# A change to a kernel

A Trainium2 kernel in raw Bass. Each change is traced through the code before it is run; then its result is given, and at the end why.

## The inputs

From the reference program:

~~~python
kernel_name = 'mk_conv_seq_d2_conv_nchw128_r2_251faa'
~~~

The reference program's inputs, by name, type and shape:

~~~text
x: float32 [8, 64, 64, 64]
L0_conv_k_td: float32 [9, 64, 64]
L0_conv_k_dt: float32 [9, 64, 64]
L0_conv_k_lr: float32 [9, 64, 64]
L0_conv_k_rl: float32 [9, 64, 64]
L1_conv_w_fc1: float32 [16, 64]
L1_conv_ln1_w: float32 [16]
L1_conv_ln1_b: float32 [16]
L1_conv_w_fc2: float32 [1600, 16]
L1_conv_ln2_w: float32 [64]
L1_conv_ln2_b: float32 [64]
L1_conv_w_expand: float32 [256, 64]
L1_conv_w_shrink: float32 [64, 256]
L1_conv_grn_gamma: float32 [256]
L1_conv_grn_beta: float32 [256]
~~~

## The kernel

This version passes the check below. Parts that the changes do not touch are left out, as marked.

~~~python
import math
from contextlib import ExitStack
import concourse.bass as bass
from concourse import mybir
F32 = mybir.dt.float32
F32R = mybir.dt.float32r
BF16 = mybir.dt.bfloat16
ALU = mybir.AluOpType
ACT = mybir.ActivationFunctionType
AX = mybir.AxisListType
P = 128
B, C, H, W = 8, 64, 64, 64
TAPS = 9
REACH = 2
OFFSETS = 2 * REACH + 1
WP, HP = W // 2, H // 2
PADDED = WP + 2 * REACH
LINE = B * WP
UNROLL = 12
ROWS_A_LOAD = 4
SLOTS = 4
STAGES = 3
LOADS = H // ROWS_A_LOAD
BG = B // 2
K = 5
KD = 3
CR, CE = C // 4, 4 * C
HALVES = CE // P
EPS = 1e-6
T_GROUP = P // CR
T_GROUPS = -(-K * K // T_GROUP)
UNITS = 2 * B
ROWS = HP // 2
UCOLS = ROWS * W
CROWS = ROWS // 2
COLS = CROWS * W
SUBS = 2
STAT_COLS = UCOLS // 4 // SUBS
XW, XJ = W + K - 1, HP + 2
PE_TAPS = [(1, s) for s in range(K)]
DVE_TAPS = [("cross", 0), ("cross", 1), ("cross", 3), ("cross", 4), ("up", 0), ("up", 4), ("down", 0), ("down", 4),
            ("cross", 2)]
MIDDLE = [("down", 2), ("up", 2)]
ACT_TAPS = [MIDDLE + [("up", 1), ("down", 1)], MIDDLE[::-1] + [("up", 1), ("down", 1)]]
POOL_TAPS = [("up", 3), ("down", 3)]
def build(nc, x, k_td, k_dt, k_lr, k_rl, fc1, ln1_w, ln1_b, fc2, ln2_w, ln2_b,
          expand, shrink, gamma, beta, out):
    with ExitStack() as ctx:
        ctx.enter_context(nc.allow_non_contiguous_dma(reason="small parameters and rows of images"))
        psum = ctx.enter_context(nc.psum_tensor("psum", [P, 8, 512], F32))
        bank = [psum[:, i, :] for i in range(8)]
        def sb(name, shape, dt=F32):
            return ctx.enter_context(nc.sbuf_tensor(name, shape, dt))
        kept = dict(
# ... lines 55 to 57 left out
            centre=sb("centre", [P, 2, C]),
            line_sum=sb("line_sum", [P, B, HP]),
            pick=sb("pick", [P, 32 + 2 * SUBS - 2]),
            mean_ce=sb("mean_ce", [P, 1]),
            fc1_t=sb("fc1_t", [P, CR]),
            ln1_wb=sb("ln1_wb", [B, 2, CR]),
            fc2_t=sb("fc2_t", [P, T_GROUPS, P]),
            own_t=sb("own_t", [P, T_GROUP]),
            expand_t=sb("expand_t", [P, HALVES, P]),
            shrink_t=sb("shrink_t", [P, HALVES, C]),
            ln2=sb("ln2", [P, 2]),
            gamma=sb("gamma", [P, HALVES]),
            beta=sb("beta", [P, HALVES]),
            spread=sb("spread", [P, 4 * SUBS, P]),
        )
        scans(nc, bank, kept, x, (k_td, k_dt, k_lr, k_rl), fc1, ln1_w, ln1_b, fc2, ln2_w, ln2_b,
              expand, shrink, gamma, beta)
        block_two(nc, psum, kept, out)
def scans(nc, bank, kept, x, kernels, fc1, ln1_w, ln1_b, fc2, ln2_w, ln2_b,
          expand, shrink, gamma, beta):
    ident = kept["ident"]
    x_flat = kept["x"][:, :, :, :].rearrange("p b j w -> p b (j w)")
    by_w = x_flat.rearrange("p b (h i) -> p b h i", i=WP)
    line_ps, prep_ps = bank[0:SLOTS], bank[SLOTS:8]
    with ExitStack() as ctx:
        def sb(name, shape, dt=F32):
            return ctx.enter_context(nc.sbuf_tensor(name, shape, dt))
        def sem(name):
            return ctx.enter_context(nc.semaphore(name))
        by_h = sb("by_h", [P, B, W, HP])
        stage = sb("stage", [P, STAGES, BG, ROWS_A_LOAD, W])
        taps = sb("taps", [P, 4, OFFSETS, 2, C])
        taps_hi = sb("taps_hi", [P, 4, OFFSETS, P], F32R)
# ... lines 91 to 121 left out
        N_PARAMS = 15
# ... lines 123 to 142 left out
        def row_of(s, k):
            return k if s % 2 == 0 else k * -1 + (counts[s] - 1)
        def line_of(s, k):
            return line(s, row_of(s, k))
        block = ctx.enter_context(nc.Block())
        @block.sync
        def _(sp):
            def load(n):
                for g in range(2):
                    sp.dma_start(
                        stage[C * g:C * g + C, n % STAGES, :, :, :].rearrange("c b h w -> c b (h w)"),
                        x[BG * g:BG * g + BG, :, ROWS_A_LOAD * n:ROWS_A_LOAD * (n + 1), :]
                        .rearrange("b c h w -> c b (h w)")).then_inc(x_loaded[n % STAGES], 16)
            def load_taps(s):
                k = kernels[s].rearrange("t i o -> i t o")
                for pi in range(2):
                    for po in range(2):
                        lo = pi - po
                        d0 = 1 if lo < 0 else 0
                        n = OFFSETS - abs(lo)
                        t0 = lo + 2 * d0
                        sp.dma_start(taps[C * pi:C * pi + C, s, d0:d0 + n, po, :],
                                     k[:, t0:t0 + 2 * n - 1:2, :]).then_inc(taps_loaded[s], 16)
            load(0)
            sp.wait_ge(taps_zero, 1)
            load_taps(0)
            load(1)
            load_taps(1)
            load(2)
            for s in range(2, 4):
                load_taps(s)
            sp.dma_start(fc1_in[:, 0, :], fc1).then_inc(params, 16)
            sp.dma_start(fc1_in[:, 1, :], fc1).then_inc(params, 16)
            for h in range(2):
                sp.dma_start(fc2_in[C * h:C * h + C, :],
                             fc2.rearrange("(c t) r -> c (t r)", t=K * K)).then_inc(params, 16)
                sp.dma_start(expand_in[:, :, h, :],
                             expand.rearrange("(m o) c -> o m c", m=HALVES)).then_inc(params, 16)
                sp.dma_start(ln2[C * h:C * h + C, 0:1],
                             ln2_w.rearrange("(c a) -> c a", a=1)).then_inc(params, 16)
                sp.dma_start(ln2[C * h:C * h + C, 1:2],
                             ln2_b.rearrange("(c a) -> c a", a=1)).then_inc(params, 16)
            sp.dma_start(shrink_in[:, :], shrink).then_inc(params, 16)
            sp.dma_start(kept["gamma"][:, :], gamma.rearrange("(m o) -> o m", m=HALVES)).then_inc(params, 16)
            sp.dma_start(kept["beta"][:, :], beta.rearrange("(m o) -> o m", m=HALVES)).then_inc(params, 16)
            for i, v in enumerate((ln1_w, ln1_b)):
                sp.dma_start(kept["ln1_wb"][:, i, :],
                             v.rearrange("(a r) -> a r", a=1).to_broadcast([B, CR])).then_inc(params, 16)
            for n in range(STAGES, LOADS):
                sp.wait_ge(x_spread, 4 * (n - STAGES + 1))
                load(n)
        @block.gpsimd
        def _(pool):
            pool.memset(ident[:, :], 0.0).then_inc(ident_zero, 1)
            pool.wait_ge(ident_zero, 1)
            pool.affine_select(out=ident[:, :], in_=ident[:, :], compare_op=ALU.not_equal, fill=1.0,
                               base=0, pattern=[[-1, P]], channel_multiplier=1).then_inc(ident_ready, 1)
            pool.memset(kept["pick"][:, :], 0.0)
            pool.memset(kept["mean_ce"][:, :], 1.0 / CE)
            pool.memset(kept["centre"][:, :, :], 0.0).then_inc(consts, 1)
            own = kept["own_t"][:, :]
            pool.memset(own, 1.0).then_inc(mask_step, 1)
            pool.wait_ge(mask_step, 1)
            pool.affine_select(out=own, in_=own, compare_op=ALU.is_ge, fill=0.0, base=0,
                               pattern=[[-CR, T_GROUP]], channel_multiplier=1).then_inc(mask_step, 1)
            pool.wait_ge(mask_step, 2)
            pool.affine_select(out=own, in_=own, compare_op=ALU.is_ge, fill=0.0, base=CR - 1,
                               pattern=[[CR, T_GROUP]], channel_multiplier=-1).then_inc(mask_step, 1)
            def step(s, k, slot):
                n = first[s] + k
                x_line = line_of(s, k)
                pool.wait_ge(high_ready, n + 1)
                pool.tensor_tensor(rest[:, slot % 2, :].rearrange("p (b i) -> p b i", b=B), x_line,
                                   line_hi[:, (slot + 1) % SLOTS, :, REACH:REACH + WP].bitcast(F32),
                                   ALU.subtract).then_inc(rest_ready, 1)
            def add_line(n, last_line):
                pool.wait_ge(line_done, n)
                pool.wait_ge(summed, n - first[3])
                pool.tensor_tensor(line_sum, line_sum, last_line, ALU.add).then_inc(summed, 1)
            def step_and_sum(s, k, slot):
                step(s, k, slot)
                if not isinstance(k, int) or k > 0:
                    add_line(first[s] + k, kept_line(s, k * -1 + counts[s]))
            for s in range(3):
                run(pool, s, step)
            line_sum = kept["line_sum"][:, :, :]
            pool.wait_ge(line_done, first[3])
            pool.tensor_copy(line_sum, line(3, W - 1)).then_inc(summed, 1)
            run(pool, 3, step_and_sum)
            add_line(first[3] + counts[3], kept_line(3, 0))
        @block.scalar
        def _(act):
# ... lines 235 to 246 left out
            def turn(r, j, hp, count):
                if count is not None:
                    act.wait_ge(line_done, count)
                for p in range(2):
# ... lines 251 to 255 left out
                    src = (by_w[C * p:C * p + C, :, r, :] if isinstance(r, int) else
                           by_w[C * p:C * p + C, :, bass.ds(r, 1), :].rearrange("c b a i -> c b (a i)"))
                    act.activation(dst, src, ACT.Copy).then_inc(turned, 1)
            def split_taps(s):
                act.wait_ge(taps_loaded[s], 64)
# ... lines 261 to 274 left out
            def turn_line(i, u):
                turn(i * -UNROLL + (H - u), i * (-UNROLL // 2) + (H - u) // 2, (H - u) % 2,
                     first[1] + u - 1 + UNROLL * i)
# ... lines 278 to 308 left out
            def split_low(s):
                dve.tensor_tensor(taps_lo[:, s, :, :], taps[:, s, :, :, :].rearrange("p d o c -> p d (o c)"),
                                  taps_hi[:, s, :, :].bitcast(F32), ALU.subtract).then_inc(taps_ready, 1)
# ... lines 312 to 385 left out
        def _(pe):
            def main_product(s, k, slot):
                n = first[s] + k
                if not isinstance(n, int) or n > 0:
                    pe.wait_ge(high_ready, n)
                for d in range(OFFSETS):
                    mm = pe.matmul(line_ps[slot][:, 0:LINE], taps_hi[:, s, d, :],
                                   line_hi[:, slot, :, d:d + WP], start=(d == 0), stop=(d == OFFSETS - 1))
                mm.then_inc(main_done, 1)
            def low_products(s, k, slot):
                n = first[s] + k
                for d in range(OFFSETS):
                    pe.matmul(line_ps[slot][:, 0:LINE], taps_lo[:, s, d, :],
                              line_hi[:, slot, :, d:d + WP], start=False, stop=False,
                              skip_group_check=True)
                if not isinstance(n, int) or n > 0:
                    pe.wait_ge(low_ready, n)
                for d in range(OFFSETS):
                    mm = pe.matmul(line_ps[slot][:, 0:LINE], taps_hi[:, s, d, :],
                                   line_lo[:, slot, :, d:d + WP], start=False, stop=(d == OFFSETS - 1),
                                   skip_group_check=True)
                mm.then_inc(low_done, 1)
            def step(s, k, slot):
                main_product(s, k + 1, (slot + 1) % SLOTS)
                low_products(s, k, slot)
            def scan(s):
                main_product(s, 0, first[s] % SLOTS)
                for k in range(head[s] - 1):
                    step(s, k, (first[s] + k) % SLOTS)
                with pe.Fori(0, counts[s] // UNROLL) as i:
                    for u in range(UNROLL):
                        step(s, UNROLL * i + (head[s] - 1 + u), (first[s] + head[s] - 1 + u) % SLOTS)
                pe.wait_ge(high_ready, first[s] + counts[s])
                low_products(s, counts[s] - 1, (first[s] + counts[s] - 1) % SLOTS)
            def prepare():
                pe.wait_ge(params, 16 * N_PARAMS)
                pe.wait_ge(ident_ready, 1)
                for m in range(HALVES):
                    pe.transpose(prep_ps[0][:, m * P:(m + 1) * P],
                                 expand_in[:, m, :, :].rearrange("o a c -> o (a c)"), ident[:, :])
                for m in range(HALVES):
                    pe.transpose(prep_ps[1][:, m * C:(m + 1) * C], shrink_in[:, m * P:(m + 1) * P], ident[0:C, 0:C])
                pe.transpose(prep_ps[1][:, HALVES * C:HALVES * C + CR], fc1_in[:, :, :].rearrange("r a c -> r (a c)"),
                             ident[0:CR, 0:CR])
                for g in range(T_GROUPS):
                    n = min(P, K * K * CR - g * P)
                    mm = pe.transpose(prep_ps[2][0:n, g * P:(g + 1) * P], fc2_in[:, g * P:g * P + n], ident[:, :])
                mm.then_inc(prep_mm, 1)
            pe.wait_ge(line_zero, 1)
            pe.wait_ge(taps_ready, 1)
            scan(0)
            pe.wait_ge(taps_ready, 2)
            scan(1)
            prepare()
            pe.wait_ge(taps_ready, 3)
            pe.wait_ge(line_zero, 2)
            scan(2)
            pe.wait_ge(taps_ready, 4)
            scan(3)
def block_two(nc, psum, kept, out):
# ... lines 446 to 448 left out
    with ExitStack() as ctx:
        def sb(name, shape, dt=F32):
            return ctx.enter_context(nc.sbuf_tensor(name, shape, dt))
        def sem(name):
            return ctx.enter_context(nc.semaphore(name))
        N_DVE, N_ACT, N_POOL = len(DVE_TAPS), len(ACT_TAPS[0]), len(POOL_TAPS)
        PART_STEPS = N_ACT - 1 + N_POOL
        VAR_STEPS = 2
        WIDE = 3
        RESP_STEPS = 5
        x_hi = sb("x_hi", [P, 2, ROWS, XW], F32R)
        x_lo = sb("x_lo", [P, 2, ROWS, XW], F32R)
        dyn_hi = sb("dyn_hi", [P, 2, len(PE_TAPS), 2, C], F32R)
        dyn_lo = sb("dyn_lo", [P, 2, len(PE_TAPS), 2, C], F32R)
        crossed = sb("crossed", [P, 2, ROWS, W])
        prod = sb("prod", [P, N_ACT - 1, ROWS, W])
        own = sb("own", [P, ROWS, W])
        part = sb("part", [P, 2, ROWS, W])
        inner = sb("inner", [P, 2, ROWS, W])
        squares = sb("squares", [P, UCOLS])
        mean_sq = sb("mean_sq", [P, STAT_COLS])
        var = sb("var", [P, STAT_COLS])
        std = sb("std", [P, STAT_COLS])
        rstd = sb("rstd", [P, STAT_COLS])
        normed = sb("normed", [P, 2, COLS])
        wide = sb("wide", [P, HALVES, 2, WIDE, UCOLS])
        energy = sb("energy", [P, HALVES, 2])
        resp = sb("resp", [P, 6, HALVES])
        shrink_now = sb("shrink_now", [P, HALVES, C])
        expand_w = sb("expand_w", [P, HALVES, P])
# ... lines 479 to 513 left out
        squared = sem("squared")
        stats_done = sem("stats_done")
        mean_squared = sem("mean_squared")
        var_step = sem("var_step")
        std_ready = sem("std_ready")
        rstd_ready = sem("rstd_ready")
        wide_done = sem("wide_done")
        normed_ready = sem("normed_ready")
        exp_done = sem("exp_done")
        gelu_done = sem("gelu_done")
        energy_ready = sem("energy_ready")
        energy_summed = sem("energy_summed")
        resp_root = sem("resp_root")
        resp_step = sem("resp_step")
        resp_mean = sem("resp_mean")
        out_done = sem("out_done")
        finished = sem("finished")
        stored = sem("stored")
        SLOTS_RUN = range(-1, UNITS + 3)
        def place(u, kind, col):
            b, h = u // 2, u % 2
            dw = col - 2
            w0, w1 = max(0, -dw), min(W, W - dw)
            j0, j1 = ROWS * h, ROWS * (h + 1)
            if kind == "up":
                lo = max(j0, 1)
                return (x[:, b, lo - 1:j1 - 1, w0 + dw:w1 + dw], slice(lo - j0, ROWS), slice(w0, w1),
                        tap_all[:, col, b:b + 1])
            if kind == "down":
                hi = min(j1, HP - 1)
                return (x[:, b, j0 + 1:hi + 1, w0 + dw:w1 + dw], slice(0, hi - j0), slice(w0, w1),
                        tap_all[:, (K - 1) * K + col, b:b + 1])
            return crossed[:, h, :, w0 + dw:w1 + dw], slice(0, ROWS), slice(w0, w1), tap_cross[:, col, b:b + 1]
        block = ctx.enter_context(nc.Block())
        @block.sync
        def _(sp):
            o = out.rearrange("b c (j p) w -> b p c j w", p=2)
            def cross(u):
                b, h = u // 2, u % 2
                if u >= 2:
                    sp.wait_ge(tap_step, N_DVE * (u - 1))
                lo, hi = max(ROWS * h - 1, 0), min(ROWS * (h + 1) + 1, HP)
                sp.dma_start(crossed[0:C, h, ROWS - (ROWS * (h + 1) - 1 - lo):ROWS, :],
                             x[C:P, b, lo:ROWS * (h + 1) - 1, :]).then_inc(crossed_loaded[h], 16)
                sp.dma_start(crossed[C:P, h, 0:hi - ROWS * h - 1, :],
                             x[0:C, b, ROWS * h + 1:hi, :]).then_inc(crossed_loaded[h], 16)
            def store(u):
                b, j = u // 2, ROWS * (u % 2)
                sp.wait_ge(finished, 2 * (u + 1))
                for p in range(2):
                    sp.dma_start(o[b, p][:, j:j + ROWS, :], x[C * p:C * p + C, b, j:j + ROWS, :]).then_inc(stored, 16)
            cross(0)
            for s in SLOTS_RUN:
                if s + 2 < UNITS:
                    cross(s + 2)
                if s >= 3:
                    store(s - 3)
            sp.wait_ge(stored, 32 * UNITS)
        @block.gpsimd
        def _(pool):
            for t in (x_hi, x_lo):
                for w in (0, W + 2):
                    pool.memset(t[:, :, :, w:w + 2].bitcast(F32), 0.0)
            pool.memset(eps_col[:, :], EPS).then_inc(pads, 1)
            def split_low(u):
                pool.wait_ge(conv_done, 2 * (u - 1))
                pool.wait_ge(xhi_ready, u + 1)
                pool.tensor_tensor(x_lo[:, u % 2, :, 2:2 + W], x[:, u // 2, ROWS * (u % 2):ROWS * (u % 2 + 1), :],
                                   x_hi[:, u % 2, :, 2:2 + W].bitcast(F32), ALU.subtract).then_inc(xlo_ready, 1)
            def add_part(u, rows, cols, other):
                dst = part[:, u % 2, rows, cols]
                pool.tensor_tensor(dst, dst, other, ALU.add).then_inc(part_step, 1)
            def add_product(u, n):
                _, rows, cols, _ = place(u, *ACT_TAPS[u % 2][n])
                pool.wait_ge(prod_ready, N_ACT * u + n + 1)
                pool.wait_ge(part_step, PART_STEPS * u + n - 1)
                add_part(u, rows, cols, prod[:, n - 1, rows, cols])
            def own_tap(u, n):
                src, rows, cols, weight = place(u, *POOL_TAPS[n])
                step = PART_STEPS * u + N_ACT - 1 + n
                pool.wait_ge(part_step, step)
                pool.tensor_scalar(own[:, rows, cols], src, weight, None, ALU.mult).then_inc(own_step, 1)
                pool.wait_ge(own_step, N_POOL * u + n + 1)
                add_part(u, rows, cols, own[:, rows, cols])
            def add_inner(u):
                pool.wait_ge(part_step, PART_STEPS * (u + 1))
                pool.wait_ge(tap_step, N_DVE * (u + 1))
                dst = inner[:, u % 2, :, :]
                pool.tensor_tensor(dst, dst, part[:, u % 2, :, :], ALU.add).then_inc(inner_ready, 1)
            pool.wait_ge(taps_known, 1)
            for u in range(UNITS):
                for n in range(1, N_ACT):
                    add_product(u, n)
                if u + 2 < UNITS:
                    split_low(u + 2)
                for n in range(N_POOL):
                    own_tap(u, n)
                add_inner(u)
        @block.scalar
        def _(act):
            def split_high(u):
                if u >= 2:
                    act.wait_ge(conv_done, 2 * (u - 1))
                act.activation(x_hi[:, u % 2, :, 2:2 + W], x[:, u // 2, ROWS * (u % 2):ROWS * (u % 2 + 1), :],
                               ACT.Copy).then_inc(xhi_ready, 1)
            def product(u, n):
                src, rows, cols, weight = place(u, *ACT_TAPS[u % 2][n])
                if n == 0:
                    if u >= 2:
                        act.wait_ge(inner_ready, u - 1)
                    dst = part[:, u % 2, rows, cols]
                else:
                    if u >= 1:
                        act.wait_ge(part_step, PART_STEPS * (u - 1) + n)
                    dst = prod[:, n - 1, rows, cols]
                act.activation(dst, src, ACT.Copy, scale=weight).then_inc(prod_ready, 1)
            def square(u):
                act.wait_ge(inner_ready, u + 1)
                if u > 0:
                    act.wait_ge(stats_done, u)
                if u > 1:
                    act.wait_ge(energy_ready, 2 * (u - 1))
                act.activation(squares[:, :], inner[:, u % 2, :, :].rearrange("p j w -> p (j w)"),
                               ACT.Square).then_inc(squared, 1)
            def square_mean(u):
                act.wait_ge(stats_done, u + 1)
                act.activation(mean_sq[:, :], stat_ps[:, 0:STAT_COLS], ACT.Square).then_inc(mean_squared, 1)
            def root(u):
                act.wait_ge(var_step, VAR_STEPS * (u + 1))
                if u > 0:
                    act.wait_ge(rstd_ready, u)
                act.activation(std[:, :], var[:, :], ACT.Sqrt, bias=eps_col[:, :]).then_inc(std_ready, 1)
            def root_energy(b):
                act.wait_ge(energy_summed, b + 1)
                if b > 0:
                    act.wait_ge(resp_step, RESP_STEPS * b)
                act.activation(resp[:, 1, :], resp[:, 0, :], ACT.Sqrt).then_inc(resp_root, 1)
            def gelu(u, c, m):
                act.wait_ge(exp_done, 2 * (2 * u + c) + m + 1)
                if m == 0 and u >= WIDE:
                    act.wait_ge(out_done, 2 * (u - WIDE) + c + 1)
                act.activation(wide[:, m, :, u % WIDE, c * COLS:(c + 1) * COLS], exp_ps[:, :, :],
                               ACT.Gelu, bias=expand_bias[:, m:m + 1]).then_inc(gelu_done, 1)
            def add_squares(u, m):
                b, h = u // 2, u % 2
                act.wait_ge(gelu_done, 4 * (u + 1))
                if h == 0 and b > 0:
                    act.wait_ge(energy_summed, b)
                if u + m > 0:
                    act.wait_ge(energy_ready, 2 * u + m)
                if m == 0 and u + 1 < UNITS:
                    act.wait_ge(stats_done, u + 2)
                act.activation(squares[:, :].bitcast(BF16).rearrange("p (a n) -> p a n", a=2),
                               wide[:, m, :, u % WIDE, :], ACT.Square,
                               accum_out=energy[:, m, h:h + 1]).then_inc(energy_ready, 1)
            split_high(0)
            split_high(1)
            act.wait_ge(weights_mm, 1)
            act.activation(expand_w[:, :, :], exp_ps[:, 0, 0:HALVES * P].rearrange("p (m o) -> p m o", m=HALVES), ACT.Copy)
            act.activation(expand_bias[:, :], exp_ps[:, 1, 0:HALVES], ACT.Copy)
            act.activation(out_bias[:, :], exp_ps[:, 1, HALVES:HALVES + 1], ACT.Copy).then_inc(weights_ready, 1)
            act.wait_ge(pads, 1)
            act.wait_ge(hid_var, 1)
            act.activation(hid_stat[:, 2:3], hid_stat[:, 1:2], ACT.Sqrt, bias=eps_col[0:B, :],
                           scale=1.0 / CR).then_inc(hid_sd, 1)
            act.wait_ge(taps_known, 1)
            for s in SLOTS_RUN:
                w, v = s - 1, s - 3
                def products(lo, hi):
                    if s + 1 < UNITS:
                        for n in range(lo, min(hi, N_ACT)):
                            product(s + 1, n)
                if w in range(UNITS):
                    square(w)
                if 2 <= s + 2 < UNITS:
                    split_high(s + 2)
                products(0, 1)
                if w in range(UNITS):
                    square_mean(w)
                    root(w)
                if w - 1 in range(UNITS):
                    add_squares(w - 1, 0)
                    add_squares(w - 1, 1)
                if v >= 0 and v % 2 == 0:
                    root_energy(v // 2)
                for i in range(4):
                    if w in range(UNITS):
                        gelu(w, i // 2, i % 2)
                    products(i + 1, i + 2)
        @block.vector
        def _(dve):
            n_chain = [0]
            def link(ins):
                n_chain[0] += 1
                ins.then_inc(chain, 1)
                dve.wait_ge(chain, n_chain[0])
            def split_low(u):
                dve.wait_ge(xhi_ready, u + 1)
                dve.tensor_tensor(x_lo[:, u, :, 2:2 + W], x[:, 0, ROWS * u:ROWS * (u + 1), :],
                                  x_hi[:, u, :, 2:2 + W].bitcast(F32), ALU.subtract).then_inc(xlo_first, 1)
            def make_dyn(b):
                shape = [P, 2 * len(PE_TAPS), C]
                diagonal = kept["ident_half"][:, :].rearrange("p (a c) -> p a c", a=1).to_broadcast(shape)
                if b >= 2:
                    dve.wait_ge(conv_done, 4 * (b - 1))
                for t, full in ((tap_hi, dyn_hi), (tap_lo, dyn_lo)):
                    t = t[:, b, :, :].bitcast(F32).rearrange("p t (o a) -> p (t o) a", a=1).to_broadcast(shape)
                    last = dve.tensor_tensor(full[:, b % 2, :, :, :].rearrange("p t o c -> p (t o) c"),
                                             diagonal, t, ALU.mult)
                last.then_inc(dyn_ready, 1)
            def take_tap(u, i):
                src, rows, cols, weight = place(u, *DVE_TAPS[i])
                if i == 0:
                    dve.wait_ge(conv_done, 2 * (u + 1))
                    dve.wait_ge(crossed_loaded[u % 2], 32 * (u // 2 + 1))
                else:
                    dve.wait_ge(tap_step, N_DVE * u + i)
                if i == N_DVE - 1 and u >= 2:
                    dve.wait_ge(normed_ready, 2 * (u - 1))
                here = acc[:, u % 2, rows, cols]
                dst = inner[:, u % 2, :, :] if i == N_DVE - 1 else here
                dve.scalar_tensor_tensor(out=dst, in0=src, scalar=weight, in1=here, op0=ALU.mult,
                                         op1=ALU.add).then_inc(tap_step, 1)
            def make_var(u):
                dve.wait_ge(mean_squared, u + 1)
                if u > 0:
                    dve.wait_ge(std_ready, u)
                squares_mean = stat_ps[:, STAT_COLS:2 * STAT_COLS]
                dve.tensor_tensor(var[:, :], squares_mean, mean_sq[:, :], ALU.subtract).then_inc(var_step, 1)
                dve.wait_ge(var_step, VAR_STEPS * u + 1)
                dve.scalar_tensor_tensor(out=var[:, :], in0=var[:, :], scalar=0.0, in1=squares_mean, op0=ALU.max,
                                         op1=ALU.min).then_inc(var_step, 1)
            def make_rstd(u):
                dve.wait_ge(std_ready, u + 1)
                if u > 0:
                    dve.wait_ge(wide_done, 2 * u)
                dve.reciprocal(rstd[:, :], std[:, :]).then_inc(rstd_ready, 1)
            def norm(u, c):
                k = 2 * u + c
                dve.wait_ge(wide_done, k + 1)
                if k >= 2:
                    dve.wait_ge(exp_done, 2 * k - 2)
                dve.tensor_tensor(normed[:, c, :],
                                  inner[:, u % 2, c * CROWS:(c + 1) * CROWS, :].rearrange("p j w -> p (j w)"),
                                  stat_ps[:, :], ALU.mult).then_inc(normed_ready, 1)
            def sum_energy(b):
                dve.wait_ge(energy_ready, 4 * (b + 1))
                dve.tensor_reduce(resp[:, 0, :], energy[:, :, :], AX.X, ALU.add).then_inc(energy_summed, 1)
            def respond(b):
                n = RESP_STEPS * b
                dve.wait_ge(resp_mean, b + 1)
                dve.tensor_scalar(resp[:, 2, 0:1], out_ps[:, 0:1], EPS, None, ALU.add).then_inc(resp_step, 1)
                dve.wait_ge(resp_step, n + 1)
                dve.reciprocal(resp[:, 3, 0:1], resp[:, 2, 0:1]).then_inc(resp_step, 1)
                dve.wait_ge(resp_step, n + 2)
                dve.scalar_tensor_tensor(out=resp[:, 4, :], in0=resp[:, 1, :], scalar=resp[:, 3, 0:1],
                                         in1=kept["gamma"][:, :], op0=ALU.mult, op1=ALU.mult).then_inc(resp_step, 1)
                dve.wait_ge(resp_step, n + 3)
                dve.tensor_scalar(resp[:, 5, :], resp[:, 4, :], 1.0, None, ALU.add).then_inc(resp_step, 1)
                dve.wait_ge(resp_step, n + 4)
                shape = [P, HALVES, C]
                dve.tensor_tensor(shrink_now[:, :, :], kept["shrink_t"][:, :, :],
                                  resp[:, 5, :].rearrange("p (m a) -> p m a", a=1).to_broadcast(shape),
                                  ALU.mult).then_inc(resp_step, 1)
            def finish(u, c):
                k = 2 * u + c
                b, j = u // 2, ROWS * (u % 2) + CROWS * c
                dve.wait_ge(out_done, k + 1)
                here = x[:, b, j:j + CROWS, :].rearrange("p j w -> p (j w)")
                dve.scalar_tensor_tensor(out=here, in0=out_ps[:, :], scalar=out_bias[:, :], in1=here,
                                         op0=ALU.add, op1=ALU.add).then_inc(finished, 1)
            dve.tensor_reduce(pooled[:, :], kept["line_sum"][:, :, :], AX.X, ALU.add).then_inc(pooled_ready, 1)
            dve.memset(crossed[0:C, 0, 0, :], 0.0)
            link(dve.memset(crossed[C:P, 1, ROWS - 1, :], 0.0))
            dve.wait_ge(pool_mm, 1)
            link(dve.tensor_reduce(hid_stat[:, 0:1], out_ps[0:B, 0:CR], AX.X, ALU.add))
# ... lines 790 to 794 left out
            dve.wait_ge(hid_sd, 1)
            link(dve.reciprocal(hid_stat[:, 3:4], hid_stat[:, 2:3]))
            link(dve.scalar_tensor_tensor(out=hid[:, 2, :], in0=hid[:, 0, :], scalar=hid_stat[:, 3:4],
                                          in1=kept["ln1_wb"][:, 0, :], op0=ALU.mult, op1=ALU.mult))
# ... lines 799 to 818 left out
            link(dve.tensor_tensor(tap_lo[:, :, :, :], tap[:, :, :, :], tap_hi[:, :, :, :].bitcast(F32), ALU.subtract))
            make_dyn(0)
            dve.tensor_copy(tap_cross[0:C, :, :], tap_all[0:C, K:2 * K, :])
            link(dve.tensor_copy(tap_cross[C:P, :, :], tap_all[C:P, 3 * K:4 * K, :]))
            dve.sem_inc(taps_known, 1)
            for s in SLOTS_RUN:
                w, v = s - 1, s - 3
                responds = v >= 0 and v % 2 == 0
                taken = [0]
                def take(n):
                    if s in range(UNITS):
                        for i in range(taken[0], min(taken[0] + n, N_DVE)):
                            take_tap(s, i)
                    taken[0] += n
                take(2)
                if w in range(UNITS):
                    make_var(w)
                take(2)
                if w in range(UNITS):
                    make_rstd(w)
                if responds:
                    sum_energy(v // 2)
                if s % 2 == 0 and (s + 2) // 2 < B:
                    make_dyn((s + 2) // 2)
                take(1)
                if w in range(UNITS):
                    norm(w, 0)
                if responds:
                    respond(v // 2)
                take(1)
                if v >= 0:
                    finish(v, 0)
                take(1)
                if w in range(UNITS):
                    norm(w, 1)
                take(1)
                if v >= 0:
                    finish(v, 1)
                take(N_DVE)
        @block.tensor
        def _(pe):
            for m in range(HALVES):
                pe.matmul(exp_ps[:, 0, m * P:(m + 1) * P], kept["centre"][:, :, :].rearrange("p o c -> p (o c)"),
                          kept["expand_t"][:, m, :], start=True, stop=True)
            for m in range(HALVES):
                pe.matmul(exp_ps[:, 1, m:m + 1], kept["expand_t"][0:C, m, :], kept["ln2"][0:C, 1:2], start=True, stop=True)
            for hp in range(2):
                for m in range(HALVES):
# ... lines 867 to 869 left out
            pe.wait_ge(pooled_ready, 1)
            pe.matmul(out_ps[0:B, 0:CR], pooled[:, :], kept["fc1_t"][:, :], start=True, stop=True).then_inc(pool_mm, 1)
            pe.wait_ge(hid_ready, 1)
            pe.matmul(out_ps[:, 2 * CR:2 * CR + B],
                      hid_each[:, :, :].rearrange("b t r -> b (t r)"),
                      kept["ident"][0:B, 0:B], start=True, stop=True).then_inc(pool_mm, 1)
            pe.wait_ge(own_ready, 1)
            for g in range(T_GROUPS):
                n = min(T_GROUP, K * K - T_GROUP * g)
                mm = pe.matmul(stat_ps[:, g * T_GROUP * B:(g * T_GROUP + n) * B], kept["fc2_t"][0:n * CR, g, :],
                               hid_own[0:n * CR, 0:n, :].rearrange("k t b -> k (t b)"), start=True, stop=True)
            mm.then_inc(pool_mm, 1)
            PIECES = 3
            def convolve(u, piece):
                b = u // 2
                c, piece = divmod(piece, PIECES)
                if piece == 0 and c == 0:
                    if u >= 2:
                        pe.wait_ge(tap_step, N_DVE * (u - 1))
                        pe.wait_ge(xlo_ready, u - 1)
                    else:
                        pe.wait_ge(pads, 1)
                        pe.wait_ge(xlo_first, u + 1)
                    if u % 2 == 0:
                        pe.wait_ge(dyn_ready, b + 1)
                products = [(n, part) for n in range(len(PE_TAPS)) for part in range(3)]
                per = len(products) // PIECES
                for n, part in products[per * piece:per * (piece + 1)]:
                    _, col = PE_TAPS[n]
                    weight, image = ((dyn_hi, x_hi), (dyn_hi, x_lo), (dyn_lo, x_hi))[part]
                    mm = pe.matmul(conv_ps[:, 2 * (u % 2) + c, :], weight[:, b % 2, n, :, :].rearrange("p o c -> p (o c)"),
                                   image[:, u % 2, CROWS * c:CROWS * (c + 1), col:col + W],
                                   start=((n, part) == products[0]), stop=((n, part) == products[-1]))
                if piece == PIECES - 1:
                    mm.then_inc(conv_done, 1)
            def statistics(u):
                pe.wait_ge(squared, u + 1)
                if u > 0:
                    pe.wait_ge(normed_ready, 2 * u)
                flat = inner[:, u % 2, :, :].rearrange("p j w -> p (j w)")
                for n, image in enumerate((flat, squares)):
                    for k in range(SUBS):
                        for g in range(4):
                            at = (g * SUBS + k) * STAT_COLS
                            mm = pe.matmul(stat_ps[32 * g:32 * g + 32, n * STAT_COLS:(n + 1) * STAT_COLS],
                                           kept["pick"][:, 2 * (SUBS - 1 - k):2 * (SUBS - 1 - k) + 32],
                                           image[:, at:at + STAT_COLS], start=(k == 0), stop=(k == SUBS - 1))
                mm.then_inc(stats_done, 1)
            def widen(u, c):
                pe.wait_ge(rstd_ready, u + 1)
                if c > 0:
                    pe.wait_ge(normed_ready, 2 * u + c)
                per = 2 * SUBS
                for g in range(per):
                    mm = pe.matmul(stat_ps[:, g * STAT_COLS:(g + 1) * STAT_COLS], kept["spread"][:, per * c + g, :],
                                   rstd[:, :], start=True, stop=True)
                mm.then_inc(wide_done, 1)
            def expand(u, c, m):
                e = 2 * (2 * u + c) + m
                if m == 0:
                    pe.wait_ge(normed_ready, 2 * u + c + 1)
                if e > 0:
                    pe.wait_ge(gelu_done, e)
                else:
                    pe.wait_ge(weights_ready, 1)
                for hp in range(2):
                    half = slice(C * hp, C * hp + C)
                    mm = pe.matmul(exp_ps[:, hp, :], expand_w[half, m, :], normed[half, c, :], start=True, stop=True)
                mm.then_inc(exp_done, 1)
            def respond(b):
                pe.wait_ge(resp_root, b + 1)
                if b > 0:
                    pe.wait_ge(finished, 4 * b)
                for m in range(HALVES):
                    mm = pe.matmul(out_ps[:, 0:1], kept["mean_ce"][:, :].to_broadcast([P, P]), resp[:, 1, m:m + 1],
                                   start=(m == 0), stop=(m == HALVES - 1))
                mm.then_inc(resp_mean, 1)
            def shrink(u, c):
                k = 2 * u + c
                b, q = k // 4, k % 4
                if q == 0:
                    pe.wait_ge(resp_step, RESP_STEPS * (b + 1))
                else:
                    pe.wait_ge(finished, k)
                for m in range(HALVES):
                    for hp in range(2):
                        mm = pe.matmul(out_ps[C * hp:C * hp + C, :], shrink_now[:, m, :],
                                       wide[:, m, hp, u % WIDE, c * COLS:(c + 1) * COLS],
                                       start=(m == 0), stop=(m == HALVES - 1))
                mm.then_inc(out_done, 1)
            for s in SLOTS_RUN:
                u, w, v = s + 1, s - 1, s - 3
                def conv(piece):
                    if u < UNITS:
                        convolve(u, piece)
                def at_w(stage, *which):
                    if w in range(UNITS):
                        stage(w, *which)
                def at_v(stage, *which):
                    if v >= 0:
                        stage(v, *which)
                conv(0)
                at_w(statistics)
                conv(1)
                conv(2)
                conv(3)
                if v >= 0 and v % 2 == 0:
                    respond(v // 2)
                at_w(widen, 0)
                at_v(shrink, 0)
                at_w(expand, 0, 0)
                at_w(widen, 1)
                conv(4)
                at_w(expand, 0, 1)
                at_v(shrink, 1)
                at_w(expand, 1, 0)
                conv(5)
                at_w(expand, 1, 1)
_INS = ['x', 'L0_conv_k_td', 'L0_conv_k_dt', 'L0_conv_k_lr', 'L0_conv_k_rl', 'L1_conv_w_fc1', 'L1_conv_ln1_w',
        'L1_conv_ln1_b', 'L1_conv_w_fc2', 'L1_conv_ln2_w', 'L1_conv_ln2_b', 'L1_conv_w_expand',
        'L1_conv_w_shrink', 'L1_conv_grn_gamma', 'L1_conv_grn_beta']
_OUT = ((8, 64, 64, 64), 'float32')
def kernel(**inputs):
    import numpy as _np
# ... lines 994 to 998 left out
    for name in _INS:
        a = _np.ascontiguousarray(inputs[name])
        arrays[f"in_{name}_dram"] = a
        args.append(nc.dram_tensor(f"in_{name}_dram", a.shape, _mybir.dt.from_np(a.dtype), kind="ExternalInput").ap())
    shape, dtype = _OUT
    args.append(nc.dram_tensor("out_0_dram", shape, _mybir.dt.from_np(_np.dtype(dtype)), kind="ExternalOutput").ap())
# ... lines 1005 to 1008 left out
~~~

## The check

Each version is built for the chip and then run in the instruction-level simulator with its race detector on. The run must end, and the outputs must be finite and agree with the reference within bounds. A version can fail by a data race, a semaphore race, a deadlock, NaN or inf, wrong values, a read of memory that it has not written, or a refusal by the build. The simulator fills memory that was never written with NaN and refuses most reads of bytes that still belong to an earlier tile.

## Change 1, to the kernel above

~~~diff
--- before.py
+++ after.py
@@ -61,7 +61,6 @@
             mean_ce=sb("mean_ce", [P, 1]),
             fc1_t=sb("fc1_t", [P, CR]),
             ln1_wb=sb("ln1_wb", [B, 2, CR]),
-            fc2_t=sb("fc2_t", [P, T_GROUPS, P]),
             own_t=sb("own_t", [P, T_GROUP]),
             expand_t=sb("expand_t", [P, HALVES, P]),
             shrink_t=sb("shrink_t", [P, HALVES, C]),
@@ -70,6 +69,10 @@
             beta=sb("beta", [P, HALVES]),
             spread=sb("spread", [P, 4 * SUBS, P]),
         )
+        at = -(-nc.sbuf_base // 32) * 32
+        sb("slab", [P, ROWS * W + 8])
+        kept["fc2_t"] = nc.alloc_sbuf_tensor_at("fc2_t", [P, T_GROUPS, P], F32, offset=at)
+        kept["own"] = nc.alloc_sbuf_tensor_at("own", [P, ROWS, W], F32, offset=at)
         scans(nc, bank, kept, x, (k_td, k_dt, k_lr, k_rl), fc1, ln1_w, ln1_b, fc2, ln2_w, ln2_b,
               expand, shrink, gamma, beta)
         block_two(nc, psum, kept, out)
@@ -455,6 +458,7 @@
         PART_STEPS = N_ACT - 1 + N_POOL
         VAR_STEPS = 2
         WIDE = 3
+        INNERS = 3
         RESP_STEPS = 5
         x_hi = sb("x_hi", [P, 2, ROWS, XW], F32R)
         x_lo = sb("x_lo", [P, 2, ROWS, XW], F32R)
@@ -462,14 +466,14 @@
         dyn_lo = sb("dyn_lo", [P, 2, len(PE_TAPS), 2, C], F32R)
         crossed = sb("crossed", [P, 2, ROWS, W])
         prod = sb("prod", [P, N_ACT - 1, ROWS, W])
-        own = sb("own", [P, ROWS, W])
+        own = kept["own"]
         part = sb("part", [P, 2, ROWS, W])
-        inner = sb("inner", [P, 2, ROWS, W])
+        inner = sb("inner", [P, INNERS, ROWS, W])
         squares = sb("squares", [P, UCOLS])
         mean_sq = sb("mean_sq", [P, STAT_COLS])
         var = sb("var", [P, STAT_COLS])
         std = sb("std", [P, STAT_COLS])
-        rstd = sb("rstd", [P, STAT_COLS])
+        rstd = sb("rstd", [P, 2, STAT_COLS])
         normed = sb("normed", [P, 2, COLS])
         wide = sb("wide", [P, HALVES, 2, WIDE, UCOLS])
         energy = sb("energy", [P, HALVES, 2])
@@ -529,7 +533,7 @@
         out_done = sem("out_done")
         finished = sem("finished")
         stored = sem("stored")
-        SLOTS_RUN = range(-1, UNITS + 3)
+        SLOTS_RUN = range(-1, UNITS + 4)
         def place(u, kind, col):
             b, h = u // 2, u % 2
             dw = col - 2
@@ -566,8 +570,8 @@
             for s in SLOTS_RUN:
                 if s + 2 < UNITS:
                     cross(s + 2)
-                if s >= 3:
-                    store(s - 3)
+                if s >= 4:
+                    store(s - 4)
             sp.wait_ge(stored, 32 * UNITS)
         @block.gpsimd
         def _(pool):
@@ -598,7 +602,7 @@
             def add_inner(u):
                 pool.wait_ge(part_step, PART_STEPS * (u + 1))
                 pool.wait_ge(tap_step, N_DVE * (u + 1))
-                dst = inner[:, u % 2, :, :]
+                dst = inner[:, u % INNERS, :, :]
                 pool.tensor_tensor(dst, dst, part[:, u % 2, :, :], ALU.add).then_inc(inner_ready, 1)
             pool.wait_ge(taps_known, 1)
             for u in range(UNITS):
@@ -631,9 +635,9 @@
                 act.wait_ge(inner_ready, u + 1)
                 if u > 0:
                     act.wait_ge(stats_done, u)
-                if u > 1:
-                    act.wait_ge(energy_ready, 2 * (u - 1))
-                act.activation(squares[:, :], inner[:, u % 2, :, :].rearrange("p j w -> p (j w)"),
+                if u > 0:
+                    act.wait_ge(energy_ready, 2 * u)
+                act.activation(squares[:, :], inner[:, u % INNERS, :, :].rearrange("p j w -> p (j w)"),
                                ACT.Square).then_inc(squared, 1)
             def square_mean(u):
                 act.wait_ge(stats_done, u + 1)
@@ -661,8 +665,8 @@
                     act.wait_ge(energy_summed, b)
                 if u + m > 0:
                     act.wait_ge(energy_ready, 2 * u + m)
-                if m == 0 and u + 1 < UNITS:
-                    act.wait_ge(stats_done, u + 2)
+                if m == 0:
+                    act.wait_ge(stats_done, u + 1)
                 act.activation(squares[:, :].bitcast(BF16).rearrange("p (a n) -> p a n", a=2),
                                wide[:, m, :, u % WIDE, :], ACT.Square,
                                accum_out=energy[:, m, h:h + 1]).then_inc(energy_ready, 1)
@@ -678,28 +682,27 @@
                            scale=1.0 / CR).then_inc(hid_sd, 1)
             act.wait_ge(taps_known, 1)
             for s in SLOTS_RUN:
-                w, v = s - 1, s - 3
+                w, e, v = s - 1, s - 2, s - 4
                 def products(lo, hi):
                     if s + 1 < UNITS:
                         for n in range(lo, min(hi, N_ACT)):
                             product(s + 1, n)
+                if 2 <= s + 2 < UNITS:
+                    split_high(s + 2)
+                for i in range(4):
+                    if e in range(UNITS):
+                        gelu(e, i // 2, i % 2)
+                    products(i, i + 1)
+                products(4, N_ACT)
+                if e in range(UNITS):
+                    add_squares(e, 0)
+                    add_squares(e, 1)
                 if w in range(UNITS):
                     square(w)
-                if 2 <= s + 2 < UNITS:
-                    split_high(s + 2)
-                products(0, 1)
-                if w in range(UNITS):
                     square_mean(w)
                     root(w)
-                if w - 1 in range(UNITS):
-                    add_squares(w - 1, 0)
-                    add_squares(w - 1, 1)
-                if v >= 0 and v % 2 == 0:
-                    root_energy(v // 2)
-                for i in range(4):
-                    if w in range(UNITS):
-                        gelu(w, i // 2, i % 2)
-                    products(i + 1, i + 2)
+                if e in range(UNITS) and e % 2:
+                    root_energy(e // 2)
         @block.vector
         def _(dve):
             n_chain = [0]
@@ -728,10 +731,10 @@
                     dve.wait_ge(crossed_loaded[u % 2], 32 * (u // 2 + 1))
                 else:
                     dve.wait_ge(tap_step, N_DVE * u + i)
-                if i == N_DVE - 1 and u >= 2:
-                    dve.wait_ge(normed_ready, 2 * (u - 1))
+                if i == N_DVE - 1 and u >= INNERS:
+                    dve.wait_ge(normed_ready, 2 * (u - INNERS + 1))
                 here = acc[:, u % 2, rows, cols]
-                dst = inner[:, u % 2, :, :] if i == N_DVE - 1 else here
+                dst = inner[:, u % INNERS, :, :] if i == N_DVE - 1 else here
                 dve.scalar_tensor_tensor(out=dst, in0=src, scalar=weight, in1=here, op0=ALU.mult,
                                          op1=ALU.add).then_inc(tap_step, 1)
             def make_var(u):
@@ -745,16 +748,16 @@
                                          op1=ALU.min).then_inc(var_step, 1)
             def make_rstd(u):
                 dve.wait_ge(std_ready, u + 1)
-                if u > 0:
-                    dve.wait_ge(wide_done, 2 * u)
-                dve.reciprocal(rstd[:, :], std[:, :]).then_inc(rstd_ready, 1)
+                if u > 1:
+                    dve.wait_ge(wide_done, 2 * (u - 1))
+                dve.reciprocal(rstd[:, u % 2, :], std[:, :]).then_inc(rstd_ready, 1)
             def norm(u, c):
                 k = 2 * u + c
                 dve.wait_ge(wide_done, k + 1)
                 if k >= 2:
                     dve.wait_ge(exp_done, 2 * k - 2)
                 dve.tensor_tensor(normed[:, c, :],
-                                  inner[:, u % 2, c * CROWS:(c + 1) * CROWS, :].rearrange("p j w -> p (j w)"),
+                                  inner[:, u % INNERS, c * CROWS:(c + 1) * CROWS, :].rearrange("p j w -> p (j w)"),
                                   stat_ps[:, :], ALU.mult).then_inc(normed_ready, 1)
             def sum_energy(b):
                 dve.wait_ge(energy_ready, 4 * (b + 1))
@@ -822,39 +825,38 @@
             link(dve.tensor_copy(tap_cross[C:P, :, :], tap_all[C:P, 3 * K:4 * K, :]))
             dve.sem_inc(taps_known, 1)
             for s in SLOTS_RUN:
-                w, v = s - 1, s - 3
-                responds = v >= 0 and v % 2 == 0
+                w, e, v = s - 1, s - 2, s - 4
                 taken = [0]
                 def take(n):
                     if s in range(UNITS):
                         for i in range(taken[0], min(taken[0] + n, N_DVE)):
                             take_tap(s, i)
                     taken[0] += n
-                take(2)
-                if w in range(UNITS):
-                    make_var(w)
-                take(2)
-                if w in range(UNITS):
-                    make_rstd(w)
-                if responds:
-                    sum_energy(v // 2)
-                if s % 2 == 0 and (s + 2) // 2 < B:
-                    make_dyn((s + 2) // 2)
                 take(1)
-                if w in range(UNITS):
-                    norm(w, 0)
-                if responds:
-                    respond(v // 2)
+                if e in range(UNITS):
+                    norm(e, 0)
                 take(1)
                 if v >= 0:
                     finish(v, 0)
                 take(1)
-                if w in range(UNITS):
-                    norm(w, 1)
-                take(1)
+                if e in range(UNITS):
+                    norm(e, 1)
+                take(2)
+                if s % 2 == 0 and (s + 2) // 2 < B:
+                    make_dyn((s + 2) // 2)
                 if v >= 0:
                     finish(v, 1)
+                take(2)
+                if w in range(UNITS):
+                    make_var(w)
+                take(1)
+                if e in range(UNITS) and e % 2:
+                    sum_energy(e // 2)
+                if w in range(UNITS):
+                    make_rstd(w)
                 take(N_DVE)
+                if e in range(UNITS) and e % 2:
+                    respond(e // 2)
         @block.tensor
         def _(pe):
             for m in range(HALVES):
@@ -906,7 +908,7 @@
                 pe.wait_ge(squared, u + 1)
                 if u > 0:
                     pe.wait_ge(normed_ready, 2 * u)
-                flat = inner[:, u % 2, :, :].rearrange("p j w -> p (j w)")
+                flat = inner[:, u % INNERS, :, :].rearrange("p j w -> p (j w)")
                 for n, image in enumerate((flat, squares)):
                     for k in range(SUBS):
                         for g in range(4):
@@ -917,12 +919,14 @@
                 mm.then_inc(stats_done, 1)
             def widen(u, c):
                 pe.wait_ge(rstd_ready, u + 1)
+                if c == 0 and u + 1 < UNITS:
+                    pe.wait_ge(var_step, VAR_STEPS * (u + 2))
                 if c > 0:
                     pe.wait_ge(normed_ready, 2 * u + c)
                 per = 2 * SUBS
                 for g in range(per):
                     mm = pe.matmul(stat_ps[:, g * STAT_COLS:(g + 1) * STAT_COLS], kept["spread"][:, per * c + g, :],
-                                   rstd[:, :], start=True, stop=True)
+                                   rstd[:, u % 2, :], start=True, stop=True)
                 mm.then_inc(wide_done, 1)
             def expand(u, c, m):
                 e = 2 * (2 * u + c) + m
@@ -958,33 +962,36 @@
                                        start=(m == 0), stop=(m == HALVES - 1))
                 mm.then_inc(out_done, 1)
             for s in SLOTS_RUN:
-                u, w, v = s + 1, s - 1, s - 3
+                u, w, e, v = s + 1, s - 1, s - 2, s - 4
                 def conv(piece):
                     if u < UNITS:
                         convolve(u, piece)
                 def at_w(stage, *which):
                     if w in range(UNITS):
                         stage(w, *which)
+                def at_e(stage, *which):
+                    if e in range(UNITS):
+                        stage(e, *which)
                 def at_v(stage, *which):
                     if v >= 0:
                         stage(v, *which)
+                at_e(widen, 0)
+                at_v(shrink, 0)
+                at_e(expand, 0, 0)
                 conv(0)
-                at_w(statistics)
+                at_e(expand, 0, 1)
+                at_e(widen, 1)
                 conv(1)
+                at_e(expand, 1, 0)
+                at_v(shrink, 1)
+                at_e(expand, 1, 1)
                 conv(2)
                 conv(3)
-                if v >= 0 and v % 2 == 0:
-                    respond(v // 2)
-                at_w(widen, 0)
-                at_v(shrink, 0)
-                at_w(expand, 0, 0)
-                at_w(widen, 1)
                 conv(4)
-                at_w(expand, 0, 1)
-                at_v(shrink, 1)
-                at_w(expand, 1, 0)
+                at_w(statistics)
                 conv(5)
-                at_w(expand, 1, 1)
+                if e in range(UNITS) and e % 2:
+                    respond(e // 2)
 _INS = ['x', 'L0_conv_k_td', 'L0_conv_k_dt', 'L0_conv_k_lr', 'L0_conv_k_rl', 'L1_conv_w_fc1', 'L1_conv_ln1_w',
         'L1_conv_ln1_b', 'L1_conv_w_fc2', 'L1_conv_ln2_w', 'L1_conv_ln2_b', 'L1_conv_w_expand',
         'L1_conv_w_shrink', 'L1_conv_grn_gamma', 'L1_conv_grn_beta']
~~~

### Trace

1. The diff in order.
- `fc2_t` leaves the pooled list. A `slab` of `ROWS * W + 8` fp32 is allocated, and `fc2_t` and `own` become two views at the offset `at`.
- `INNERS = 3`; `inner` grows to three buffers and `rstd` to two; `own` is taken from `kept`.
- `SLOTS_RUN` ends one slot later, and the store moves to `s - 4`.
- Pool's `add_inner` indexes `inner` modulo 3.
- Activation: `square` waits `energy_ready >= 2 * u`; `add_squares` waits `stats_done >= u + 1`. The loop gets e = s-2 and v = s-4 and is reordered.
- Vector: the `inner` reuse wait is `2 * (u - INNERS + 1)`; `make_rstd` alternates buffers; the loop is reordered.
- Tensor: `widen` gets a `var_step` wait and reads `rstd[:, u % 2, :]`; the loop is reordered.

2. Slab. ROWS = 16 and W = 64, so the slab holds 1032 * 4 = 4128 bytes. `own` takes 4096 and `fc2_t` takes 4 * 128 * 4 = 2048. `at` rounds `nc.sbuf_base` up to 32 bytes, so it moves at most 31 bytes, within the 32 spare bytes. Does `own` overwrite `fc2_t` while it is needed? Pool's first `own_tap` comes after `pool.wait_ge(taps_known, 1)`. The tensor reads of `fc2_t` end in `mm.then_inc(pool_mm, 1)`, and the taps are derived from that product in partly omitted vector lines, before `dve.sem_inc(taps_known, 1)`. The dependency of the taps on the product orders the reuse as far as the printed lines show.

3. Space in block two. Main buffers: x 65536, x_hi/x_lo 17408, dyn 10240, crossed 8192, prod 12288, part 8192, inner 12288, squares 4096, normed 4096, wide 49152, spread 4096, slab 4128: 199712. Adding the visible smaller ones: ident (taken as 128 columns) 512, centre 512, line_sum 1024, pick 136, expand_t 1024, shrink_t 512, about 252 of other constants, three statistic buffers 1536, rstd 1024, shrink_now 512, expand_w 1024, and about 64 for energy and resp: about 207844. The Trainium skill's SBUF page gives about 208 KiB usable, 212992 bytes. The tap and hidden-layer buffers are in omitted lines, so the exact total cannot be formed; the printed sum stays below the limit by about 5 KB. No overflow is shown. The scans' total also has omitted parts; the net growth there is 2080 bytes.

4. `inner` with three buffers. Tap 8 of unit 3 writes buffer 0 and waits `normed_ready >= 2 * (3 - 3 + 1)` = 2, which both halves of unit 0 give. Vector issues `norm(e = 1, ...)` in slot 3 and norm(0) in slot 2, so the wait is on earlier work. Does the tensor read of buffer 0 in `statistics(0)` finish too? norm(0) depends on rstd(0), which depends on `stats_done`. This closes.

5. `wide` with three buffers. In slot s, gelu writes unit s-2 and shrink reads unit s-4. For unit 3 (slot 5), `out_done >= 2 * 0 + c + 1` needs shrink(0, c), issued in slot 4. This closes.

6. `rstd` in two buffers. `make_rstd(2)` waits `wide_done >= 2`, both widens of unit 0. That protects buffer 0. The data ordering holds, provided the widens run.

7. The widen wait, by hand. The added lines are `if c == 0 and u + 1 < UNITS:` and `pe.wait_ge(var_step, VAR_STEPS * (u + 2))`, with VAR_STEPS = 2. UNITS is 16. For u = 0 the wait is `var_step >= 4`. Who increments `var_step`? Only `make_var`, twice per unit. Unit 0 brings it to 2, so 4 needs `make_var(1)` complete.

8. What does `make_var(1)` need? `dve.wait_ge(mean_squared, u + 1)` is `mean_squared >= 2`, so `square_mean(1)` on Activation. That does `act.wait_ge(stats_done, u + 1)`, i.e. `stats_done >= 2`, so `statistics(1)` on Tensor. `stats_done` rises by one per `statistics` call and nowhere else in the printed lines.

9. Where does Tensor issue these? The loop has `u, w, e, v = s + 1, s - 1, s - 2, s - 4`.
- Slot 1: w = 0, e = -1. `at_e(widen, 0)` does nothing; `at_w(statistics)` issues statistics(0), so `stats_done` reaches 1.
- Slot 2: w = 1, e = 0. `at_e(widen, 0)` stands first, so widen(0, 0) with its wait for `var_step >= 4` comes before `at_w(statistics)`, which would issue statistics(1), later in the same slot.
The wait blocks Tensor's own stream before statistics(1). The Trainium skill's TensorE page allows only LDWEIGHTS to be pulled ahead of in-flight matmuls, and matmuls keep program order; statistics(1) cannot pass the wait.

10. Could unit 0's wait be satisfied by an offset in the counts? Slot 1 gives statistics(0), square_mean(0) and make_var(0), leaving `var_step` = 2. Activation in slot 2 first meets gelu(0), which needs `exp_done`, hence expand(0, 0), also behind the blocked widen. Vector in slot 2 meets norm(0, 0) after one tap, needing `wide_done >= 1`, again from that widen. All three engines stop: Tensor on `var_step`, Activation on `exp_done`, Vector on `wide_done`. No preset or initial value of `var_step` appears, and vector setup lines that are omitted precede the loop in a passing kernel whose `make_var` counts exactly `VAR_STEPS * u + 1`; an extra increment there would break that meaning.

11. Is any earlier failure on the way? In slots -1, 0 and 1 Tensor runs convolve(0), convolve(1), convolve(2) and statistics(0). Does convolve(2) get `tap_step >= N_DVE` and `xlo_ready >= 1`? Taps of unit 0 are taken in vector slot 0, and Pool's split_low(2) comes after the products of unit 0, needing `xhi_ready >= 3`, from split_high(2) in slot 0. These arrive. `square(0)` waits only for `inner_ready >= 1`. In slot 1 Activation issues square(0), square_mean(0), root(0), and Vector make_var(0), make_rstd(0). All can finish.

12. The remaining places. `square(w)` waits `energy_ready >= 2 * w`, and add_squares(e = w-1) precedes it, which closes. respond(0) in slot 3 waits `finished` only for b > 0, and for b = 1 (slot 5) needs 4, reached by finish(1, 1) in slot 5. The response path has no cycle of its own.

13. Weighing. The slab, the three `inner` buffers and the response path close on printed lines, with space not fully summable. The `var_step` wait in widen(0, 0) demands the variance of unit 1, whose statistics stand behind that widen on the same queue. The cycle Tensor, Activation, Vector is met in slot 2 on every schedule, before any output is stored. The forecast is a deadlock.

Verdict before the run: it deadlocks (chance of passing: 3 in 100).

### Result

The version deadlocked.

~~~text
DeadlockException: Deadlock detected!
simulate(): machine quiescent with 40 timeline(s) still parked — deadlock:
  core 0 I-4031: parked on SemWait { wait: SyncWait { sync_type: semaphore, id: 145, ant_name: Some("tap_step"), wait_mode: sem_ge_imm, wait_value: Some(27), wait_reg: None }, receive_overhead_ns: 0 }
  core 0 I-4191: parked on SemWait { wait: SyncWait { sync_type: semaphore, id: 145, ant_name: Some("tap_step"), wait_mode: sem_ge_imm, wait_value: Some(27), wait_reg: None }, receive_overhead_ns: 35 }
  core 0 I-4529: parked on SemWait { wait: SyncWait { sync_type: semaphore, id: 158, ant_name: Some("exp_done"), wait_mode: sem_ge_imm, wait_value: Some(1), wait_reg: None }, receive_overhead_ns: 8 }
[cut]
~~~

## Trying a fix

Steps 7 to 10 found it. The message's `exp_done` wait for 1 is `gelu(0, 0, 0)`; its two `tap_step` waits for 27 fit `cross(4)` and Pool's `add_inner(2)`, both behind Vector's blocked slot 2. The cut part would hold the `var_step` wait.

~~~diff
--- before.py
+++ after.py
@@ -920,6 +920,4 @@
             def widen(u, c):
                 pe.wait_ge(rstd_ready, u + 1)
-                if c == 0 and u + 1 < UNITS:
-                    pe.wait_ge(var_step, VAR_STEPS * (u + 2))
                 if c > 0:
                     pe.wait_ge(normed_ready, 2 * u + c)
~~~

`widen(u, 0)` overwrites only the statistics of unit u; those of u + 1 come later on Tensor. `rstd_ready >= u + 1` already follows `std_ready`, both `var_step` increments and `square_mean(u)`, so every read is over. `statistics(u + 1)` still waits for both norms. The other waits reach earlier work in the new slot order. The remaining risk is a second fault hidden since slot 2, for example in the response path or an omitted line; tracing those orders showed none. Chance of passing: 92 in 100.

The patched version passed the check.

The run confirms that without the `var_step` wait in `widen` the check ends with no deadlock, race or wrong value; it was not run on a chip. This cures the fault: the wait for a later unit's variance is gone, and `rstd_ready` still orders the overwrite of `stat_ps`. The patch adds no order and gives up only those two lines of the change. No other printed wait needs mending. The second fault that the forecast allowed for did not show.

## Why change 1 failed

The rule is queue order: a wait must not stand, on its own engine, ahead of an instruction that its count needs, directly or through other engines. It comes from the code's loop and, for the chip, from the TensorE page, where only LDWEIGHTS is pulled ahead, so a chip would hang too (not run). Before the change, `widen` followed `statistics` of the same unit, and the `rstd_ready` wait alone kept the reads of the statistics in `stat_ps` ahead of the overwrite by `widen(u, 0)`.

The trace in hindsight. Steps 7 to 9 decided it.

One slip is in step 10: "Activation in slot 2 first meets gelu(0)". `split_high(4)` comes first there; it waits for `conv_done` 6, which convolve(0), (1) and (2) supply, so it passes and gelu(0) is the first to park.

Step 10 also rested on omitted vector setup lines for `var_step`. The patched version removes only the wait and passes, which settles that doubt. The space doubt of step 3 and the omitted lines behind step 2 raised no failure, since the patched version keeps the slab and the same buffers. The trace named no second fault.

To carry over. When a software pipeline is reordered or a wait is added, find the instruction that supplies the awaited count, starting with the first trip, and check that no link of its chain of producers is issued later on the waiting engine's own queue.
